# A change to a kernel

A Trainium2 kernel in raw Bass. Each change is traced through the code before it is run; then its result is given, and at the end why.

## The inputs

From the reference program:

~~~python
kernel_name = 'mk_seq_preln_d1_jaxref_r8_f6f91c'
~~~

The reference program's inputs, by name, type and shape:

~~~text
L0_attn_x: float32 [16, 256, 128]
L0_attn_Wd_q_w: float32 [128, 64]
L0_attn_Wd_q_b: float32 [64]
L0_attn_Wu_q_w: float32 [64, 128]
L0_attn_Wu_q_b: float32 [128]
L0_attn_Wq_r_w: float32 [64, 128]
L0_attn_Wq_r_b: float32 [128]
L0_attn_Wk_r_w: float32 [128, 128]
L0_attn_Wk_r_b: float32 [128]
L0_attn_Wd_kv_w: float32 [128, 64]
L0_attn_Wd_kv_b: float32 [64]
L0_attn_Wu_k_w: float32 [64, 128]
L0_attn_Wu_k_b: float32 [128]
L0_attn_Wu_v_w: float32 [64, 128]
L0_attn_Wu_v_b: float32 [128]
L0_attn_Wo_w: float32 [128, 128]
L0_attn_Wo_b: float32 [128]
L0_ffn_gate_w: float32 [128, 24]
L0_ffn_gate_b: float32 [24]
L0_ffn_w1: float32 [24, 128, 512]
L0_ffn_b1: float32 [24, 512]
L0_ffn_w2: float32 [24, 512, 128]
L0_ffn_b2: float32 [24, 128]
~~~

## The kernel

This version passes the check below. Parts that the changes do not touch are left out, as marked.

~~~python
from contextlib import ExitStack
import numpy as np
import concourse.bass as bass
from concourse import mybir
F32 = mybir.dt.float32
BF16 = mybir.dt.bfloat16
U32 = mybir.dt.uint32
I32 = mybir.dt.int32
ALU = mybir.AluOpType
ACT = mybir.ActivationFunctionType
AX = mybir.AxisListType
P = 128
NB, S, D = 16, 256, 128
H, HD = 16, 8
DQ = 64
NE, DF, TOPK = 24, 512, 2
FC = DF // P
QT = S // P
T = NB * S
NT = T // P
NG = 4
NQ = H // NG
NP = 3
VW = 32
KR = NP * NP * HD
SCALE = float(H + 2 * DQ) ** -0.5
EPS = 1e-5
REG = T + P
ROWW = D + 4
TILES = (TOPK * T + NE * (P - 1)) // P
# ... lines 31 to 38 stand in the diff
C_EXP = C_SIN + 2 * S
# ... lines 40 to 46 stand in the diff
W_O = W_KR + 2 * P
# ... lines 48 to 57 left out
def shape_constants():
# ... lines 59 to 70 left out
    for i in range(2):
        c[:, C_COS + i * S:C_COS + (i + 1) * S] = cos
        c[:, C_SIN + i * S:C_SIN + (i + 1) * S] = sin
    c[:, C_EXP:C_EXP + NE] = np.arange(NE)
# ... lines 75 to 80 stand in the diff
    return (TOPK * (P * t + p) + k).astype(np.uint32).reshape(P, NT * TOPK)
def build(nc, x_in, w_in, r_in, b2_in, w1_in, w2_in, c_in, rows_in, out):
    with ExitStack() as ctx:
        def sb(name, shape, dt=F32):
            return ctx.enter_context(nc.sbuf_tensor(name, shape, dt))
        def ps(name, shape):
            return ctx.enter_context(nc.psum_tensor(name, shape, F32))
        def sem(name):
# ... lines 89 to 94 stand in the diff
        consts = sb("consts", [P, NCONST])
# ... lines 96 to 98 left out
        w2 = sb("w2", [P, NE, FC, D])
        rows = sb("rows", [P, NT, TOPK], U32)
        top_all = sb("top_all", [P, NT, TOPK])
        tri16 = sb("tri16", [P, P], BF16)
# ... lines 103 to 109 stand in the diff
        rstd1 = sb("rstd1", [P, NT])
        shift1 = sb("shift1", [P, NT])
# ... lines 112 to 121 stand in the diff
        vm = [sb(f"vm{i}", [P, QT, H, VW]) for i in range(2)]
        mx = [sb(f"mx{i}", [P, QT, NG]) for i in range(2)]
        mrest = sb("mrest", [P, QT, NG])
# ... lines 125 to 130 stand in the diff
            "p (i z h s) -> p i z h s", i=2, z=2, h=H)
# ... lines 132 to 134 left out
        mv2 = sb("mv2", [P, QT, 2])
# ... lines 136 to 142 stand in the diff
        arg8 = sb("arg8", [P, QT, 8], U32)
        argf = sb("argf", [P, QT, TOPK])
        oh = sb("oh", [P, QT * TOPK, NE])
        chosen = sb("chosen", [P, QT, NE], BF16)
        rk = [sb(f"rk{i}", [P, QT + 1, NE]) for i in range(2)]
        ohrk = sb("ohrk", [P, QT * TOPK, NE])
        posf = sb("posf", [P, QT * TOPK])
        pos = sb("pos", [P, QT * TOPK], U32)
        count = sb("count", [P, 3, NE])
        counti = sb("counti", [P, NE], I32)
# ... lines 153 to 160 stand in the diff
        tin = [sb(f"tin{i}", [P, ROWW]) for i in range(SLOTS)]
        ridx = [sb(f"ridx{i}", [P, 1], U32) for i in range(SLOTS)]
# ... lines 163 to 170 left out
        pa = ps("pa", [P, 512])
        pm = ps("pm", [P, 512])
        pb = ps("pb", [P, 512])
# ... lines 174 to 181 left out
        ident = consts[:, C_ID:C_ID + P]
        mturn = pm[0:NP * NG, 0:S]
        IN_USE = 2 * H * S // DF
        SPREAD = 16 * (NP + 1)
        HALF = H // 2
        ld_x0, ld_id, ld_c, ld_w, ld_x, ld_r, ld_w1, ld_b2, ld_w2 = (sem(n) for n in (
            "ld_x0", "ld_id", "ld_c", "ld_w", "ld_x", "ld_r", "ld_w1", "ld_b2", "ld_w2"))
        set_v, set_p, bias_st = sem("set_v"), sem("set_p"), sem("bias_st")
        id_done = sem("id_done")
# ... lines 191 to 196 stand in the diff
        max_in = [sem(f"max_in{j}") for j in range(NQ)]
        part1_done, rest_done, part2_done, part3_done = sem("part1_done"), sem("rest_done"), sem("part2_done"), sem("part3_done")
        stored_parts, neg_st = sem("stored_parts"), sem("neg_st")
        spread_in = [sem(f"spread_in{i}") for i in range(2)]
        s2_full, exp_done, pv_full, norm_st = sem("s2_full"), sem("exp_done"), sem("pv_full"), sem("norm_st")
        ln1_st, rstd1_st, xn_done, xb_done = sem("ln1_st"), sem("rstd1_st"), sem("xn_done"), sem("xb_done")
        xT_full, xT_done, ct_full, ct_done = sem("xT_full"), sem("xT_done"), sem("ct_full"), sem("ct_done")
        r1_full, r1_done, r2_full, r2_done = sem("r1_full"), sem("r1_done"), sem("r2_full"), sem("r2_done")
        turn_st, qk_full, qk_done = sem("turn_st"), sem("qk_full"), sem("qk_done")
        v_full, vst_done, v_done = sem("v_full"), sem("vst_done"), sem("v_done")
        wo_full, x2_done, ln2_st, rstd2_st, xn2_done = sem("wo_full"), sem("x2_done"), sem("ln2_st"), sem("rstd2_st"), sem("xn2_done")
        shift1_st = sem("shift1_st")
# ... lines 209 to 215 stand in the diff
        tT_full, tT_done, ridx_done, w1_done = sem("tT_full"), sem("tT_done"), sem("ridx_done"), sem("w1_done")
        h_full, gelu_done, y_full, y_done = sem("h_full"), sem("gelu_done"), sem("y_full"), sem("y_done")
        back = [sem(f"back{i}") for i in range(NT // CHUNK)]
        weighed, summed, stored = sem("weighed"), sem("summed"), sem("stored")
        final = [sem(f"final{i}") for i in range(2)]
        def wait(eng, s, value):
            if isinstance(value, int) and value <= 0:
                return
            eng.wait_ge(s, value)
        def known_count(eng, value):
            return value if isinstance(value, int) else eng.compute_val(value)
        def wait_apart(eng, s, value):
            if isinstance(value, int):
                wait(eng, s, value)
                return
            value = known_count(eng, value)
# ... lines 232 to 243 stand in the diff
            for k in range(UNROLL):
                step(0, k)
# ... lines 246 to 259 left out
        def expert_of(eng, tile):
            return eng.value_load(table[0:1, 0, bass.ds(tile.n, 1)], min_val=0, max_val=NE - 1)
        class Held:
# ... lines 263 to 269 stand in the diff
            return (b, s, q + 2) if q < 2 else (b + 1, 1 - s, q - 2)
        def leads(held, q):
# ... lines 272 to 285 stand in the diff
            xv = x_in.rearrange("p (t d) -> p t d", t=NT)
            sp.dma_start(x_all[:, 0:2 * QT, :], xv[:, 0:2 * QT, :]).then_inc(ld_x0, 16)
            sp.dma_start(consts[:, 0:C_COS], c_in[:, 0:C_COS]).then_inc(ld_id, 16)
# ... lines 289 to 317 left out
            def add_maxima(m, s, j):
                turned = known_count(sp, m * NQ + (j + 1))
                wait(sp, mt_done, turned)
                sp.dma_start(qrows[s][KR:KR + NP, NG * j:NG * j + NG, :], mrow[j % 2][:, :]).then_inc(max_in[j], 16)
            def store_weighed(b):
# ... lines 323 to 351 stand in the diff
                if known and b < 2:
# ... lines 353 to 355 left out
                if known and NB - 4 <= b < NB:
# ... lines 357 to 370 stand in the diff
                spread_rows(0, 0, half)
            store_parts(1)
            add_maxima(0, 0, 0)
            spread_rows(1, 1, 0)
# ... lines 375 to 390 stand in the diff
                    return
                first = sp.value_load(table[0:1, 1, bass.ds(t.n, 1)], min_val=0, max_val=NE * REG)
                wait(sp, ridx_done, t.n - (SLOTS - 1))
                sp.dma_start(tin[t.slot][:, :], dispatched[bass.ds(first, P), :]).then_inc(tile_in[t.slot], 16)
# ... lines 395 to 407 left out
        def _(pe):
# ... lines 409 to 445 left out
            def x_turned(b):
                wait(pe, xn_done, b + 1)
                wait(pe, vst_done, b)
                for t in range(QT):
                    mm = nc.tensor.transpose(pb[:, t * P:(t + 1) * P], xn[:, t, :], ident)
                mm.then_inc(xT_full, 1)
# ... lines 452 to 462 left out
            def values(b):
                for t in range(QT):
                    mm = nc.tensor.matmul(pb[:, t * P:(t + 1) * P], ct[:, t * P:(t + 1) * P],
                                          wts[:, W_U + 4 * P:W_U + 5 * P], start=True, stop=True)
# ... lines 467 to 481 stand in the diff
                for t in range(QT):
                    mm = nc.tensor.matmul(pa[:, t * NE:(t + 1) * NE], xn2T[:, t * P:(t + 1) * P],
                                          wts[:, W_G:W_G + NE], start=True, stop=True)
# ... lines 485 to 490 stand in the diff
                nc.tensor.matmul(pa[:, NE:w], one16[:, :], chosen[:, 0, :], start=False, stop=False, skip_group_check=True)
                nc.tensor.matmul(pa[:, w:w + NE], one16[:, :], chosen[:, 0, :], start=False, stop=False, skip_group_check=True)
                nc.tensor.matmul(pa[:, w:w + NE], one16[:, :], chosen[:, 1, :], start=False, stop=True,
                                 skip_group_check=True).then_inc(rank_full, 1)
            def step(b, s):
                held = Held(b)
                for h in range(H):
# ... lines 498 to 501 left out
                    if held.attend:
# ... lines 503 to 541 stand in the diff
                x_turned(m)
                compress(m)
                pe.wait_ge(ct_done, m + 1)
                wait(pe, r1_done, m)
# ... lines 546 to 555 left out
            compress(2)
# ... lines 557 to 563 stand in the diff
            for j in range(2):
# ... lines 565 to 571 left out
            for i in range(2):
                mm = nc.tensor.transpose(pa[0:1, i * P:(i + 1) * P], place_[:, i:i + 1], ident)
# ... lines 574 to 605 left out
        def _(act):
# ... lines 607 to 626 left out
            def take_xT(b):
                wait(act, xT_full, b + 1)
                nc.scalar.copy(xnT[:, :], pb[:, 0:S]).then_inc(xT_done, 1)
            def take_ct(b):
                wait(act, ct_full, b + 1)
                nc.scalar.activation(ct[:, :], pb[:, 0:S], ACT.Identity, bias=wts[:, W_B:W_B + 1]).then_inc(ct_done, 1)
            def take_weighted(b):
                wait(act, pv_full, (b + 1) * H)
                wait(act, weighed_st, b * 16)
                nc.scalar.copy(weighed_sb[:, :, :], pv[:, :, :]).then_inc(pv_done, 1)
            def take_values(b):
# ... lines 638 to 659 stand in the diff
            def step(b, s):
                held = Held(b)
                for h in range(H):
                    q, g = divmod(h, NG)
                    if g == 3 and turns(held, q):
                        m, _, j = turning(b, s, q)
# ... lines 666 to 691 stand in the diff
            for m in range(2):
# ... lines 693 to 698 left out
            take_ct(2)
# ... lines 700 to 706 stand in the diff
            nc.scalar.activation(warm[:, :], gtmp[:, 1, 0:1], ACT.Gelu)
            act.wait_ge(table_done, 1)
            def tile_step(turn, k):
# ... lines 710 to 714 left out
                for c in range(FC):
                    last = nc.scalar.activation(hT[t.pair][:, c, :], hps[t.pair][:, :, :].rearrange("p a s -> p (a s)")[:, c * P:(c + 1) * P],
# ... lines 717 to 728 left out
        def _(dve):
# ... lines 730 to 749 left out
            def take_rotary(b, full, turn, col, done, free, bank):
# ... lines 751 to 754 left out
                nc.vector.tensor_tensor(turn[:, :], bank[:, :], consts[:, col:col + 2 * S], ALU.mult).then_inc(done, 1)
            def take_qk(b, bank):
                wait(dve, qk_full, b + 1)
# ... lines 758 to 772 stand in the diff
                wait(dve, xb_done, b + 1)
                xs = x_all[:, bass.ds(b * QT, QT), :]
                nc.vector.tensor_tensor(xs, pa[:, 0:S].rearrange("p (t d) -> p t d", t=QT), xs, ALU.add).then_inc(x2_done, 1)
            def row_stats(b):
                wait_apart(dve, x2_done, b + 1)
                for t in range(QT):
                    nc.vector.bn_stats(st2[:, t, :], x_all[:, bass.ds(b * QT + t, 1), :].rearrange("p o d -> p (o d)")).then_inc(ln2_st, 1)
            def row_means(b):
                wait_apart(dve, ln2_st, b * 2 * QT + QT)
                for t in range(QT):
                    nc.vector.bn_aggr(mv2[:, t, :], st2[:, t, :]).then_inc(ln2_st, 1)
# ... lines 784 to 788 left out
            def best_scores(b):
                wait_apart(dve, sc_done, b + 1)
                for t in range(QT):
                    nc.vector.max(top8[:, t, :], sc[:, t, :]).then_inc(top_st, 1)
            def best_experts(b):
                wait_apart(dve, top_st, b * TOP + 2)
                for t in range(QT):
                    nc.vector.max_index(arg8[:, t, :], top8[:, t, :], sc[:, t, :]).then_inc(top_st, 1)
                nc.vector.tensor_copy(top_all[:, bass.ds(b * QT, QT), :], top8[:, :, 0:TOPK]).then_inc(top_st, 1)
            def expert_numbers(b):
                wait(dve, top_st, b * TOP + 5)
                nc.vector.tensor_copy(argf[:, :, :], arg8[:, :, 0:TOPK]).then_inc(top_st, 1)
            def mark(b):
                wait(dve, top_st, b * TOP + 6)
                nc.vector.tensor_tensor(oh[:, :, :], argf[:, :, :].rearrange("p t k -> p (t k)")[:, :, None].broadcast_to([P, QT * TOPK, NE]),
                                        consts[:, None, C_EXP:C_EXP + NE].broadcast_to([P, QT * TOPK, NE]), ALU.is_equal).then_inc(top_st, 1)
            def mark_tokens(b):
                wait(dve, top_st, (b + 1) * TOP)
                wait(dve, rank_full, b)
                ov = oh[:, :, :].rearrange("p (t k) e -> p t k e", k=TOPK)
                nc.vector.tensor_tensor(chosen[:, :, :], ov[:, :, 0, :], ov[:, :, 1, :], ALU.add).then_inc(chosen_done, 1)
            POS = 3
            def next_rows(b, s):
                wait(dve, rank_full, b + 1)
                wait(dve, rank_done, b + 1)
                nc.vector.tensor_tensor(rk[s][:, :, :], pa[:, 0:(QT + 1) * NE].rearrange("p (t e) -> p t e", e=NE),
                                        rk[1 - s][:, QT:QT + 1, :].broadcast_to([P, QT + 1, NE]), ALU.add).then_inc(rank_done, 1)
            def choose_rows(b, s):
                wait(dve, rank_done, b + 2)
                nc.vector.tensor_tensor(ohrk[:, :, :].rearrange("p (t k) e -> p t k e", k=TOPK),
                                        oh[:, :, :].rearrange("p (t k) e -> p t k e", k=TOPK),
                                        rk[s][:, 0:QT, None, :].broadcast_to([P, QT, TOPK, NE]), ALU.mult).then_inc(pos_st, 1)
            def sum_rows(b):
                wait(dve, pos_st, b * POS + 1)
# ... lines 823 to 912 stand in the diff
            nc.vector.memset(own_columns(0, 0, 1), 1.0).then_inc(set_v, 1)
            normalise_x(0)
            nc.vector.memset(vm[1][:, :, :, :], 0.0).then_inc(set_v, 1)
            dve.wait_ge(ld_c, 16)
# ... lines 917 to 923 stand in the diff
                c = W_B + 1 + 3 * i
                nc.vector.tensor_scalar(biasqk[:, i, :], consts[:, C_COS:C_COS + S], wts[:, c + 1:c + 2], wts[:, c:c + 1],
                                        ALU.mult, ALU.add).then_inc(bias_st, 1)
# ... lines 927 to 945 left out
            nc.vector.tensor_tensor(brow[:, R_O:R_O + D], pb[:, 0:D], brow[:, R_O:R_O + D], ALU.add).then_inc(obias_st, 1)
# ... lines 947 to 950 left out
# ... lines 951 to 956 stand in the diff
            link(nc.vector.tensor_copy(count[:, 1, :], counti[:, :]))
# ... lines 958 to 1018 left out
        def _(pool):
# ... lines 1020 to 1054 left out
            def add_out_bias(b):
                wait_apart(pool, xn_done, b + 1)
                xs = x_all[:, bass.ds(b * QT, QT), :]
                nc.gpsimd.tensor_tensor(xs, xs, brow[:, None, R_O:R_O + D].broadcast_to([P, QT, D]), ALU.add).then_inc(xb_done, 1)
# ... lines 1059 to 1066 left out
            def third_part(b):
                wait(pool, part2_done, b + 1)
                nc.gpsimd.tensor_tensor(qkp[:, :, 2, :], rest[:, :].rearrange("p (z s) -> p z s", z=2),
                                        qkp[:, :, 1, :], ALU.subtract).then_inc(part3_done, 1)
            def give_values(b, s):
                wait_apart(pool, vst_done, b + 1)
# ... lines 1073 to 1093 stand in the diff
                    deviation_x(10 * QT, NT, 6)
                if held.attend:
                    split_maxima(*turning(b, s, 0)[::2])
                if held.project:
# ... lines 1098 to 1121 stand in the diff
            nc.gpsimd.memset(powers[:, 1, :], EPS).then_inc(set_p, 1)
# ... lines 1123 to 1126 left out
            deviation_x(0, 2 * QT, 0)
# ... lines 1128 to 1134 stand in the diff
                add_biases(m)
# ... lines 1136 to 1147 left out
            for j in range(2):
# ... lines 1149 to 1154 stand in the diff
                    return
# ... lines 1156 to 1186 left out
    w2 = a["ffn_w2"].reshape(NE, FC, P, D).transpose(2, 0, 1, 3).reshape(P, NE * FC * D)
# ... lines 1188 to 1197 left out
~~~

## The check

Each version is built for the chip and then run in the instruction-level simulator with its race detector on. The run must end, and the outputs must be finite and agree with the reference within bounds. A version can fail by a data race, a semaphore race, a deadlock, NaN or inf, wrong values, a read of memory that it has not written, or a refusal by the build. The simulator fills memory that was never written with NaN and refuses most reads of bytes that still belong to an earlier tile. The race detector takes semaphore waits and drains, with what follows from them, as order. Queue order serves between TensorE's matmuls and transposes, except in the row-tile case below; on another engine it does not order a compute instruction's write after an earlier compute instruction's read, whatever the distance. It also counts as data races, when nothing orders them, two engines on one PSUM bank and 32-partition quadrant, reads included; two matmuls from different row tiles of one tiling mode into one bank and quadrant; and two Pool instructions in which different Q7 cores both read or both write the same 16 partitions, the cores being counted from each operand's start partition. A wait on an engine's compute instruction covers its earlier compute instructions. Most reads of SBUF or PSUM bytes last written under another tensor's name are refused, padding included.

## Change 1, to the kernel above

~~~diff
--- before.py
+++ after.py
@@ -31,8 +31,8 @@
 UNROLL, SLOTS = 8, 8
 TILES = -(-TILES // UNROLL) * UNROLL
 CHUNK = 4
-PADR = 1 + QT
-PLAN = 13
+PADR = 16
+PADDED, PLAN = 4, 17
 C_ID, C_TRI, C_ONE = 0, P, 2 * P
 C_COS = 3 * P
 C_SIN = C_COS + 2 * S
@@ -40,7 +40,9 @@
 C_BASE = C_EXP + NE
 C_PART = C_BASE + NE
 C_PAD = C_PART + 1
-NCONST = C_PAD + 1
+C_OWN = C_PAD + 1
+C_STEP = C_OWN + 2 * NE
+NCONST = C_STEP + 2
 W_D = 0
 W_U = W_D + P
 W_KR = W_U + 5 * P
@@ -75,6 +77,11 @@
     c[:, C_BASE:C_BASE + NE] = np.arange(NE) * REG
     c[:, C_PART] = p
     c[:, C_PAD] = TOPK * T
+    for i in range(2):
+        n = i * P + p
+        own, left = n * PADR // P, n - NE * P // PADR
+        c[:, C_OWN + i * NE:C_OWN + (i + 1) * NE] = ROWW * (own[:, None] == np.arange(NE))
+        c[:, C_STEP + i] = ROWW * np.where(left < 0, n * PADR % P, NE * REG + PADR * left)
     return c
 def result_rows():
     p, t, k = np.ogrid[0:P, 0:NT, 0:TOPK]
@@ -89,6 +96,7 @@
             return ctx.enter_context(nc.semaphore(name))
         dispatched = nc.dram_tensor("dispatched", ((NE + 1) * REG, ROWW), F32, kind="Internal").ap()
         weighed_out = nc.dram_tensor("weighed_out", (2, P, S), F32, kind="Internal").ap()
+        inverse_out = nc.dram_tensor("inverse_out", (H, S), F32, kind="Internal").ap()
         parts_out = nc.dram_tensor("parts_out", (2, NP, D * S), BF16, kind="Internal").ap()
         results = nc.dram_tensor("results", (TOPK * T, D), F32, kind="Internal").ap()
         x_all = sb("x_all", [P, NT, D])
@@ -103,7 +111,9 @@
         one16 = sb("one16", [P, P], BF16)
         ident16 = sb("ident16", [P, P], BF16)
         powers = sb("powers", [P, 3, NT])
-        biasqk = sb("biasqk", [P, 2, S])
+        work = sb("work", [P, 10 * S])
+        turn1, turn2, qk, rest, biasqk = (work[:, 2 * S * i:2 * S * (i + 1)] for i in range(5))
+        biasqk = biasqk.rearrange("p (i s) -> p i s", i=2)
         st1 = sb("st1", [P, NT, 6])
         mv1 = sb("mv1", [P, NT, 2])
         ve1 = sb("ve1", [P, NT])
@@ -112,10 +122,6 @@
         xn = sb("xn", [P, QT, D])
         xnT = sb("xnT", [P, S])
         ct = sb("ct", [P, S])
-        turn1 = sb("turn1", [P, 2 * S])
-        turn2 = sb("turn2", [P, 2 * S])
-        qk = sb("qk", [P, 2 * S])
-        rest = sb("rest", [P, 2 * S])
         weighed_sb = sb("weighed_sb", [P, 2, S])
         qkp = sb("qkp", [P, 2, NP, S], BF16)
         vst = sb("vst", [P, QT, D])
@@ -125,6 +131,7 @@
         mxp = [sb(f"mxp{i}", [P, QT, NP, NG], BF16) for i in range(2)]
         mrow = [sb(f"mrow{i}", [NP * NG, S], BF16) for i in range(2)]
         pr = [sb(f"pr{i}", [P, NG, QT, S]) for i in range(2)]
+        few = sb("few", [P, H * S // P])
         sums = sb("sums", [P, S])
         outT = sb("outT", [P, S])
         spread = w2[:, :, :, :].rearrange("p e c d -> p (e c d)")[:, 0:2 * H * S].bitcast(BF16).rearrange(
@@ -136,7 +143,7 @@
         ve2 = sb("ve2", [P, QT])
         rstd2 = sb("rstd2", [P, QT])
         shift2 = sb("shift2", [P, QT])
-        pay = sb("pay", [P, QT, TOPK, ROWW])
+        pay = [sb(f"pay{i}", [P, QT, TOPK, ROWW]) for i in range(2)]
         xn2T = sb("xn2T", [P, S])
         sc = sb("sc", [P, QT, NE])
         top8 = sb("top8", [P, QT, 8])
@@ -153,8 +160,10 @@
         past = sb("past", [P, 2, NE])
         place_ = sb("place_", [P, 4])
         table = sb("table", [1, 2, P], I32)
-        ends = sb("ends", [1, NE], I32)
-        padt = qkp[:, :, :, :].rearrange("p z i s -> p (z i s)")[:, 0:2 * PADR * ROWW].bitcast(F32).rearrange("p (k w) -> p k w", k=PADR)
+        own_ends = sb("own_ends", [P, 2, NE])
+        firsts = sb("firsts", [P, 2, 2])
+        pad_rows = sb("pad_rows", [P, 2], U32)
+        padt = work[:, 0:PADR * ROWW].rearrange("p (k w) -> p k w", k=PADR)
         warm = sb("warm", [P, 1])
         gates = sb("gates", [P, NT, TOPK])
         gtmp = sb("gtmp", [P, 2, NT])
@@ -191,6 +200,7 @@
         pad_st = sem("pad_st")
         s1_full, max_done, split_st, split_done = sem("s1_full"), sem("max_done"), sem("split_st"), sem("split_done")
         weighed_st, nums_in, sums_in, shift_st = sem("weighed_st"), sem("nums_in"), sem("sums_in"), sem("shift_st")
+        few_in, inv_out = sem("few_in"), sem("inv_out")
         obias_full, obias_st = sem("obias_full"), sem("obias_st")
         mt_full, mt_done = sem("mt_full"), sem("mt_done")
         inv_st, pv_done = sem("inv_st"), sem("pv_done")
@@ -209,7 +219,7 @@
         x2T_full, x2T_done, gate_full, sc_done = sem("x2T_full"), sem("x2T_done"), sem("gate_full"), sem("sc_done")
         top_st, chosen_done, rank_full, rank_done = sem("top_st"), sem("chosen_done"), sem("rank_full"), sem("rank_done")
         pos_st, idx_done, sent = sem("pos_st"), sem("idx_done"), sem("sent")
-        plan_st, table_full, table_done, pads_out, ends_done = sem("plan_st"), sem("table_full"), sem("table_done"), sem("pads_out"), sem("ends_done")
+        plan_st, table_full, table_done, pads_out = sem("plan_st"), sem("table_full"), sem("table_done"), sem("pads_out")
         gate_st, gexp_done = sem("gate_st"), sem("gexp_done")
         tile_in = [sem(f"tile_in{i}") for i in range(SLOTS)]
         tile_out = [sem(f"tile_out{i}") for i in range(SLOTS)]
@@ -232,12 +242,12 @@
             eng.wait_ge(ld_c, 16)
             eng.wait_ge(s, value)
         def pipeline(eng, step):
-            step(0, 0)
-            step(1, 1)
-            with eng.Fori(0, (NB - 6) // 2) as i:
+            for b in range(4):
+                step(b, b % 2)
+            with eng.Fori(0, (NB - 8) // 2) as i:
                 for odd in range(2):
-                    step(i * 2 + (2 + odd), odd)
-            for b in range(NB - 4, NB + 2):
+                    step(i * 2 + (4 + odd), odd)
+            for b in range(NB - 4, NB + 4):
                 step(b, b % 2)
         def tile_pipeline(eng, step):
             turns = TILES // UNROLL
@@ -263,7 +273,7 @@
             def __init__(self, b):
                 known = isinstance(b, int)
                 self.attend, self.lead, self.project, self.prepare = (not known or b + i < NB for i in range(4))
-                self.route, self.send = (not known or 0 <= b - i < NB for i in (1, 2))
+                self.weigh, self.mix, self.route, self.send = (not known or 0 <= b - i < NB for i in (1, 2, 3, 4))
         def leading(b, s, q):
             return (b, s, q + 3) if q < 1 else (b + 1, 1 - s, q - 1)
         def turning(b, s, q):
@@ -272,14 +282,6 @@
             return held.attend if q < 1 else held.lead
         def turns(held, q):
             return held.attend if q < 2 else held.lead
-        SP_PADS = NE // 2
-        def pad(eng, first, last):
-            eng.wait_ge(ends_done, 1)
-            with eng.Fori(0, (last - first) // 4) as i:
-                for k in range(4):
-                    end = eng.value_load(ends[0:1, bass.ds(i * 4 + (first + k), 1)], min_val=0, max_val=NE * REG - PADR * P)
-                    eng.dma_start(dispatched[bass.ds(end, PADR * P), :].rearrange("(p k) w -> p k w", p=P),
-                                  padt).then_inc(pads_out, 16)
         block = ctx.enter_context(nc.Block())
         @block.sync
         def _(sp):
@@ -323,29 +325,39 @@
                 done, read = known_count(sp, b + 1), known_count(sp, b * 16)
                 wait(sp, pv_done, done)
                 wait(sp, nums_in, read)
+                wait(sp, few_in, read)
+                sp.dma_start(weighed_out.rearrange("r p s -> p r s"), weighed_sb[:, :, :]).then_inc(weighed_st, 16)
+            def weighed_rows():
+                return weighed_out.rearrange("r (c i x) s -> (r c i) (x s)", c=NG, i=2)
+            def load_few(b):
+                stores, stored_inv = known_count(sp, (b + 1) * 16), known_count(sp, b * 16)
+                wait(sp, weighed_st, stores)
+                wait(sp, inv_out, stored_inv)
+                sp.dma_start(few[:, :], weighed_rows()[:, 0:S].rearrange("n (k w) -> n k w", k=HD)).then_inc(few_in, 16)
+            def store_inverse(b):
+                done, read = known_count(sp, b + 1), known_count(sp, b * 16)
+                wait(sp, inv_st, done)
                 wait(sp, sums_in, read)
-                sp.dma_start(weighed_out.rearrange("r p s -> p r s"), weighed_sb[:, :, :]).then_inc(weighed_st, 16)
+                sp.dma_start(inverse_out.rearrange("n (k w) -> n k w", k=HD), few[:, :]).then_inc(inv_out, 16)
             def load_weighed(b):
                 stores, used = known_count(sp, (b + 1) * 16), known_count(sp, b)
                 wait(sp, weighed_st, stores)
+                wait(sp, wo_full, used)
+                sp.dma_start(outT[:, :], weighed_rows()[:, S:(HD + 1) * S]).then_inc(nums_in, 16)
+                wait(sp, inv_out, stores)
                 wait(sp, norm_st, used)
-                rows_out = weighed_out.rearrange("r (c i x) s -> (r c i) (x s)", c=NG, i=2)
-                sp.dma_start(sums[:, :], rows_out[:, None, 0:S].broadcast_to([H, HD, S])).then_inc(sums_in, 16)
-                wait(sp, wo_full, used)
-                sp.dma_start(outT[:, :], rows_out[:, S:(HD + 1) * S]).then_inc(nums_in, 16)
+                sp.dma_start(sums[:, :], inverse_out[:, None, :].broadcast_to([H, HD, S])).then_inc(sums_in, 16)
             def step(b, s):
                 held = Held(b)
                 known = isinstance(b, int)
                 if held.lead and not (known and b == 0):
                     spread_rows(b + 1, 1 - s, 1)
-                if held.route:
+                if held.weigh:
                     store_weighed(b - 1)
                 if held.attend:
                     add_maxima(*turning(b, s, 0))
-                if held.route:
-                    load_weighed(b - 1)
-                if held.attend:
-                    add_maxima(*turning(b, s, 1))
+                if held.weigh:
+                    load_few(b - 1)
                 if held.project and not (known and b < 2):
                     e = (b - 2) * (NE // (NB - 4))
                     sp.dma_start(w1[:, bass.ds(e, NE // (NB - 4)), 0:DF], w1v[:, bass.ds(e, NE // (NB - 4)), :]).then_inc(ld_w1, 16)
@@ -357,14 +369,26 @@
                     n = (NE - IN_USE) // 4
                     e = IN_USE + n * (b - (NB - 4))
                     sp.dma_start(w2[:, e:e + n, :, :], w2v[:, e:e + n, :, :]).then_inc(ld_w2, 16)
+                if held.attend:
+                    add_maxima(*turning(b, s, 1))
+                if held.weigh:
+                    store_inverse(b - 1)
                 if held.project:
                     store_parts(b + 2)
                 if held.lead:
                     add_maxima(*turning(b, s, 2))
+                if held.weigh:
+                    load_weighed(b - 1)
+                if known and b == NB:
+                    second_weights(0, IN_USE)
                 if held.project:
                     spread_rows(b + 2, s, 0)
                 if held.lead:
                     add_maxima(*turning(b, s, 3))
+            def second_weights(first, last):
+                sp.wait_ge(s2_full, NB * H)
+                for e in range(first, last, 4):
+                    sp.dma_start(w2[:, e:e + 4, :, :], w2v[:, e:e + 4, :, :]).then_inc(ld_w2, 16)
             sp.wait_ge(neg_st, 2)
             store_parts(0)
             for half in range(2):
@@ -375,16 +399,9 @@
             add_maxima(0, 0, 1)
             spread_rows(1, 1, 1)
             pipeline(sp, step)
-            def second_weights(first, last):
-                for e in range(first, last, 4):
-                    sp.dma_start(w2[:, e:e + 4, :, :], w2v[:, e:e + 4, :, :]).then_inc(ld_w2, 16)
-            sp.wait_ge(s2_full, NB * H)
-            second_weights(0, IN_USE // 2)
-            pad(sp, 0, SP_PADS)
-            sp.dma_start(dispatched[NE * REG:NE * REG + P, :], padt[:, 0, :]).then_inc(pads_out, 16)
-            second_weights(IN_USE // 2, IN_USE)
             sp.wait_ge(table_done, 1)
             sp.wait_ge(sent, QT * TOPK * 16 * NB)
+            sp.wait_ge(pads_out, 32)
             def step(turn, k):
                 t = Tile(turn, k, 0)
                 if not t.real:
@@ -467,15 +484,16 @@
                 mm.then_inc(v_full, 1)
             def project_out(b):
                 wait(pe, norm_st, b + 1)
-                wait(pe, rank_done, b + 1)
+                wait(pe, sc_done, b)
                 for t in range(QT):
                     mm = nc.tensor.matmul(pa[:, t * P:(t + 1) * P], outT[:, t * P:(t + 1) * P],
                                           wts[:, W_O:W_O + P], start=True, stop=True)
                 mm.then_inc(wo_full, 1)
             def x2_turned(b, s):
                 wait(pe, xn2_done, b + 1)
+                wait(pe, rank_done, b + 1)
                 for t in range(QT):
-                    mm = nc.tensor.transpose(pa[:, t * P:(t + 1) * P], pay[:, t, 0, 0:D], ident)
+                    mm = nc.tensor.transpose(pa[:, t * P:(t + 1) * P], pay[s][:, t, 0, 0:D], ident)
                 mm.then_inc(x2T_full, 1)
             def gate(b):
                 wait(pe, x2T_done, b + 1)
@@ -485,6 +503,7 @@
                 mm.then_inc(gate_full, 1)
             def rank(b):
                 wait(pe, chosen_done, b + 1)
+                wait(pe, x2_done, min(b + 2, NB) if isinstance(b, int) else b + 2)
                 w = QT * NE
                 nc.tensor.matmul(pa[:, 0:w], tri16[:, :], chosen[:, :, :].rearrange("p t e -> p (t e)"),
                                  start=True, stop=False, skip_group_check=True)
@@ -503,39 +522,38 @@
                         pass2(b, s, h)
                     if g == 2 and turns(held, q):
                         turn_max(*turning(b, s, q))
-                    if held.send and (q, g) == (1, 1):
-                        rank(b - 2)
-                    if held.prepare and (q, g) == (2, 1):
-                        x_turned(b + 3)
-                    if q == 0 and g == 1 and held.route:
+                    if h == 1 and held.weigh:
                         for t in range(QT):
                             weigh(b - 1, 1 - s, NQ - 1, t)
                     if q > 0 and g % 2 == 1 and held.attend:
                         weigh(b, s, q - 1, g // 2)
                     if held.project:
-                        if (q, g) == (0, 0):
+                        if h == 0:
                             wait(pe, r1_done, b + 3)
                             rotary(b + 2, 1, r2_full, pb)
-                        elif (q, g) == (0, 3):
+                        elif h == 3:
                             wait(pe, r2_done, b + 3)
                             plain(b + 2, pb)
-                        elif (q, g) == (1, 1):
+                        elif h == 6:
                             wait(pe, qk_done, b + 3)
                             values(b + 2)
                     if held.prepare:
-                        if (q, g) == (2, 2):
+                        if h == 8:
+                            x_turned(b + 3)
+                        elif h == 10:
                             compress(b + 3)
-                        elif (q, g) == (3, 1):
+                        elif h == 13:
                             wait(pe, ct_done, b + 4)
                             rotary(b + 3, 0, r1_full, pb)
-                    if held.send:
-                        if (q, g) == (0, 0):
+                    if held.mix:
+                        if h == 4:
+                            project_out(b - 2)
+                        elif h == 12:
+                            x2_turned(b - 2, s)
+                        elif h == 14:
                             gate(b - 2)
-                    if held.route:
-                        if (q, g) == (2, 2):
-                            project_out(b - 1)
-                        elif (q, g) == (3, 3):
-                            x2_turned(b - 1, 1 - s)
+                    if held.route and h == 8:
+                        rank(b - 3)
             pe.wait_ge(ld_id, 16)
             pe.wait_ge(ld_w, 32)
             for m in range(2):
@@ -557,7 +575,7 @@
             pe.wait_ge(ct_done, 3)
             pe.wait_ge(r1_done, 2)
             rotary(2, 0, r1_full, pb)
-            pe.wait_ge(set_v, 7)
+            pe.wait_ge(set_v, 8)
             pe.wait_ge(id_done, 1)
             for h in range(NG):
                 pass1(0, 0, h)
@@ -638,22 +656,23 @@
                 wait(act, v_full, b + 1)
                 wait(act, v_done, b)
                 nc.scalar.copy(vst[:, :, :], pb[:, 0:S].rearrange("p (t d) -> p t d", t=QT)).then_inc(vst_done, 1)
-            def normalise_x(b):
+            def normalise_x(b, t):
                 if isinstance(b, int) and b < 5:
                     act.wait_ge(shift1_st, 6)
                 wait_apart(act, xT_full, b)
-                for t in range(QT):
-                    last = nc.scalar.activation(xn[:, t, :], x_all[:, bass.ds(b * QT + t, 1), :].rearrange("p o d -> p (o d)"),
-                                                ACT.Identity, bias=shift1[:, bass.ds(b * QT + t, 1)],
-                                                scale=rstd1[:, bass.ds(b * QT + t, 1)])
-                last.then_inc(xn_done, 1)
-            def normalise_rows(b):
-                wait_apart(act, sent, b * (QT * TOPK * 16))
+                last = nc.scalar.activation(xn[:, t, :], x_all[:, bass.ds(b * QT + t, 1), :].rearrange("p o d -> p (o d)"),
+                                            ACT.Identity, bias=shift1[:, bass.ds(b * QT + t, 1)],
+                                            scale=rstd1[:, bass.ds(b * QT + t, 1)])
+                if t == QT - 1:
+                    last.then_inc(xn_done, 1)
+            def normalise_rows(b, s, t):
+                if t == 0:
+                    wait_apart(act, sent, (b - 1) * (QT * TOPK * 16))
                 wait_apart(act, shift_st, (b + 1) * 2)
-                for t in range(QT):
-                    last = nc.scalar.activation(pay[:, t, :, 0:D], x_all[:, bass.ds(b * QT + t, 1), :].broadcast_to([P, TOPK, D]),
-                                                ACT.Identity, bias=shift2[:, t:t + 1], scale=rstd2[:, t:t + 1])
-                last.then_inc(xn2_done, 1)
+                last = nc.scalar.activation(pay[s][:, t, :, 0:D], x_all[:, bass.ds(b * QT + t, 1), :].broadcast_to([P, TOPK, D]),
+                                            ACT.Identity, bias=shift2[:, t:t + 1], scale=rstd2[:, t:t + 1])
+                if t == QT - 1:
+                    last.then_inc(xn2_done, 1)
             def take_x2T(b):
                 wait(act, x2T_full, b + 1)
                 nc.scalar.copy(xn2T[:, :], pa[:, 0:S]).then_inc(x2T_done, 1)
@@ -666,26 +685,27 @@
                         take_maxima(m, j)
                     if held.attend:
                         exponents(b, h)
-                    if held.route and (q, g) == (3, 2):
-                        normalise_rows(b - 1)
-                    if held.route and (q, g) == (3, 3) and not (isinstance(b, int) and b == NB):
-                        take_x2T(b - 1)
+                    if held.prepare:
+                        if h < QT:
+                            normalise_x(b + 3, h)
+                        elif h == 9:
+                            take_xT(b + 3)
+                        elif h == 11:
+                            take_ct(b + 3)
                     if held.project:
-                        if (q, g) == (1, 0):
+                        if h == 5:
                             first_part(b + 2)
-                        elif (q, g) == (1, 3):
+                        elif h == 7:
                             take_values(b + 2)
+                        elif h == 8:
                             second_part(b + 2)
-                    if held.prepare:
-                        if (q, g) == (0, 0):
-                            normalise_x(b + 3)
-                        elif (q, g) == (2, 1):
-                            take_xT(b + 3)
-                        elif (q, g) == (2, 3):
-                            take_ct(b + 3)
-                    if held.route:
-                        if (q, g) == (0, 2):
-                            take_weighted(b - 1)
+                    if held.weigh and h == 2:
+                        take_weighted(b - 1)
+                    if held.mix:
+                        if 9 <= h < 9 + QT:
+                            normalise_rows(b - 2, s, h - 9)
+                        elif h == 13:
+                            take_x2T(b - 2)
             act.wait_ge(ld_id, 16)
             nc.scalar.copy(ident16[:, :], ident).then_inc(id_done, 1)
             act.wait_ge(ld_w, 32)
@@ -700,7 +720,6 @@
             take_maxima(0, 0)
             take_maxima(0, 1)
             pipeline(act, step)
-            pad(act, SP_PADS, NE)
             act.wait_ge(gate_st, 1)
             nc.scalar.activation(gtmp[:, 1, :], gtmp[:, 0, :], ACT.Exp).then_inc(gexp_done, 1)
             act.wait_ge(gexp_done, 1)
@@ -758,15 +777,12 @@
                 wait(dve, turn_st, (b + 1) * 2)
                 wait(dve, rest_done, b)
                 nc.vector.tensor_tensor(qk[:, :], bank[:, :], turn1[:, :], ALU.add).then_inc(qk_done, 1)
-            INV = 4
-            def invert_sums(b, t):
-                if t == 0:
-                    wait(dve, sums_in, (b + 1) * 16)
-                some = sums[:, t * S // INV:(t + 1) * S // INV]
-                nc.vector.reciprocal(some, some).then_inc(inv_st, 1)
+            def invert_sums(b):
+                wait(dve, few_in, (b + 1) * 16)
+                nc.vector.reciprocal(few[:, :], few[:, :]).then_inc(inv_st, 1)
             def normalise_out(b):
                 wait(dve, nums_in, (b + 1) * 16)
-                wait(dve, inv_st, (b + 1) * INV)
+                wait(dve, sums_in, (b + 1) * 16)
                 nc.vector.tensor_tensor(outT[:, :], outT[:, :], sums[:, :], ALU.mult).then_inc(norm_st, 1)
             def take_out(b):
                 wait(dve, wo_full, b + 1)
@@ -823,90 +839,64 @@
                 nc.vector.tensor_reduce(posf[:, :], ohrk[:, :, :], AX.X, ALU.add).then_inc(pos_st, 1)
             def place(b):
                 wait(dve, pos_st, b * POS + 2)
+                wait_apart(dve, sent, b * (QT * TOPK * 16))
                 nc.vector.tensor_copy(pos[:, :], posf[:, :]).then_inc(pos_st, 1)
-            def make_padding():
-                dve.wait_ge(stored_parts, NB * 16)
-                nc.vector.memset(padt, 0.0).then_inc(pad_st, 1)
-                dve.wait_ge(pad_st, 1)
-                nc.vector.tensor_copy(padt[:, :, D].bitcast(U32),
-                                      consts[:, C_PAD:C_PAD + 1].broadcast_to([P, PADR])).then_inc(pad_st, 1)
-            def mark_ends(s):
-                dve.wait_ge(pad_st, 2)
-                dve.wait_ge(rank_done, NB)
-                nc.vector.tensor_copy(ends[:, :], rk[s][0:1, QT, :]).then_inc(ends_done, 1)
             def step(b, s):
                 held = Held(b)
                 for h in range(H):
                     q, g = divmod(h, NG)
-                    straight = isinstance(b, int) and b >= NB
                     if isinstance(b, int) and b == 0 and q < 2 and g == 0:
                         stats_x((10 + 3 * q) * QT, (13 + 3 * q) * QT)
-                    if held.project and (q, g) == (1, 0):
-                        take_qk(b + 2, pb)
-                    if held.route and (q, g) == (3, 0):
-                        row_means(b - 1)
                     if leads(held, q):
                         m, ms, j = leading(b, s, q)
                         maximum(m, ms, j, g)
-                    if held.send:
-                        if (q, g) == (0, 0):
+                    if held.project:
+                        if h == 1:
+                            take_rotary(b + 2, r2_full, turn2, C_SIN, r2_done, False, pb)
+                        elif h == 4:
+                            take_qk(b + 2, pb)
+                    if held.prepare and h == 14:
+                        take_rotary(b + 3, r1_full, turn1, C_COS, r1_done, True, pb)
+                    if held.weigh and h == 10:
+                        invert_sums(b - 1)
+                    if held.mix:
+                        if h == 3:
+                            normalise_out(b - 2)
+                        elif h == 5:
+                            take_out(b - 2)
+                        elif h == 6:
+                            row_stats(b - 2)
+                        elif h == 7:
+                            row_means(b - 2)
+                        elif h == 15:
                             gate_scores(b - 2)
-                        elif (q, g) == (0, 1):
-                            best_scores(b - 2)
-                        elif (q, g) == (0, 2):
-                            best_experts(b - 2)
-                        elif (q, g) == (0, 3):
-                            expert_numbers(b - 2)
-                        elif (q, g) == (1, 1):
-                            next_rows(b - 2, s)
-                            if straight:
-                                if b == NB:
-                                    mark_ends(s)
-                                choose_rows(b - 2, s)
-                                sum_rows(b - 2)
-                                place(b - 2)
-                        elif (q, g) == (1, 2) and not straight:
-                            sum_rows(b - 2)
-                    if held.project:
-                        if (q, g) == (0, 1):
-                            take_rotary(b + 2, r2_full, turn2, C_SIN, r2_done, False, pb)
-                    if held.prepare and (q, g) == (3, 2):
-                        take_rotary(b + 3, r1_full, turn1, C_COS, r1_done, True, pb)
                     if held.route:
-                        if (q, g) == (2, 0):
-                            invert_sums(b - 1, 0)
-                            invert_sums(b - 1, 1)
-                        elif (q, g) == (2, 1):
-                            invert_sums(b - 1, 2)
-                            invert_sums(b - 1, 3)
-                        elif (q, g) == (2, 3):
-                            take_out(b - 1)
-                    if held.send:
-                        if (q, g) == (0, 3):
-                            mark(b - 2)
-                        elif (q, g) == (1, 1) and not straight:
-                            choose_rows(b - 2, s)
-                        elif (q, g) == (1, 2) and not straight:
-                            place(b - 2)
-                    if isinstance(b, int) and b == NB - 1 and (q, g) == (2, 0):
-                        make_padding()
-                    if held.send and (q, g) == (0, 3):
-                        mark_tokens(b - 2)
-                    if held.route:
-                        if (q, g) == (2, 1):
-                            normalise_out(b - 1)
-                        elif (q, g) == (2, 3):
-                            row_stats(b - 1)
-                        elif (q, g) == (3, 3) and isinstance(b, int) and b == NB:
-                            dve.wait_ge(x2T_full, NB)
-                            nc.vector.tensor_copy(xn2T[:, :], pa[:, 0:S]).then_inc(x2T_done, 1)
+                        if h == 0:
+                            best_scores(b - 3)
+                        elif h == 2:
+                            best_experts(b - 3)
+                        elif h == 3:
+                            expert_numbers(b - 3)
+                        elif h == 5:
+                            mark(b - 3)
+                        elif h == 6:
+                            mark_tokens(b - 3)
+                        elif h == 9:
+                            next_rows(b - 3, 1 - s)
+                        elif h == 10:
+                            choose_rows(b - 3, 1 - s)
+                        elif h == 11:
+                            sum_rows(b - 3)
+                        elif h == 12:
+                            place(b - 3)
             links = [0]
             def link(ins):
                 links[0] += 1
                 ins.then_inc(plan_st, 1)
                 dve.wait_ge(plan_st, links[0])
             nc.vector.memset(vm[0][:, :, :, :], 0.0).then_inc(set_v, 1)
-            nc.vector.memset(pay[:, :, :, D:ROWW], 0.0).then_inc(set_v, 1)
+            nc.vector.memset(pay[0][:, :, :, D:ROWW], 0.0).then_inc(set_v, 1)
+            nc.vector.memset(pay[1][:, :, :, D:ROWW], 0.0).then_inc(set_v, 1)
             dve.wait_ge(ld_x0, 16)
             stats_x(0, 2 * QT)
             dve.wait_ge(set_v, 1)
@@ -917,7 +907,7 @@
             nc.vector.tensor_copy(tri16[:, :], consts[:, C_TRI:C_TRI + P]).then_inc(set_v, 1)
             nc.vector.tensor_copy(one16[:, :], consts[:, C_ONE:C_ONE + P]).then_inc(set_v, 1)
             nc.vector.tensor_copy(rk[1][:, QT, :], consts[:, C_BASE:C_BASE + NE]).then_inc(rank_done, 1)
-            dve.wait_ge(set_v, 4)
+            dve.wait_ge(set_v, 5)
             nc.vector.memset(own_columns(1, 0, 1), 1.0).then_inc(set_v, 1)
             dve.wait_ge(ld_w, 32)
             for i in range(2):
@@ -951,6 +941,11 @@
             pipeline(dve, step)
             after = rk[(NB - 1) % 2][:, QT, :]
             dve.wait_ge(rank_done, NB + 1)
+            link(nc.vector.tensor_tensor(own_ends[:, :, :], after[:, None, :].broadcast_to([P, 2, NE]),
+                                         consts[:, C_OWN:C_OWN + 2 * NE].rearrange("p (i e) -> p i e", i=2), ALU.mult))
+            link(nc.vector.tensor_reduce(firsts[:, 0, :], own_ends[:, :, :], AX.X, ALU.add))
+            link(nc.vector.tensor_tensor(firsts[:, 1, :], firsts[:, 0, :], consts[:, C_STEP:C_STEP + 2], ALU.add))
+            link(nc.vector.tensor_copy(pad_rows[:, :], firsts[:, 1, :]))
             link(nc.vector.tensor_tensor(count[:, 0, :], after, consts[:, C_BASE:C_BASE + NE], ALU.subtract))
             link(nc.vector.tensor_scalar(counti[:, :], count[:, 0, :], float(P - 1), None, ALU.add))
             link(nc.vector.tensor_scalar(counti[:, :], counti[:, :], 7, None, ALU.arith_shift_right))
@@ -1073,21 +1068,34 @@
                 wait_apart(pool, pv_full, (b - 1) * H)
                 nc.gpsimd.tensor_copy(own_columns(s, 1, HD),
                                       vst[:, :, :].rearrange("p t (n i d) -> p (t n) i d", n=H // 2, i=2)).then_inc(v_done, 1)
-            def send(b, s):
-                wait_apart(pool, sent, b * (QT * TOPK * 16))
-                nc.gpsimd.tensor_copy(pay[:, :, :, D].bitcast(U32),
-                                      rows[:, bass.ds(b * QT, QT), :]).then_inc(idx_done, 1)
-                wait(pool, idx_done, b + 1)
-                if isinstance(b, int) and b == NB - 1:
-                    pool.wait_ge(pads_out, 16 * (NE + 1))
-                wait_apart(pool, pos_st, (b + 1) * 3)
-                wait_apart(pool, xn2_done, b + 1)
-                for t in range(QT):
-                    for k in range(TOPK):
-                        n = t * TOPK + k
-                        nc.gpsimd.indirect_dma_start(
-                            dispatched, bass.IndirectOffsetOnAxis(ap=pos[:, n:n + 1], axis=0),
-                            pay[:, t, k, :], None).then_inc(sent, 16)
+            def send(b, s, t):
+                if t == 0:
+                    wait_apart(pool, sent, (b - 1) * (QT * TOPK * 16))
+                    nc.gpsimd.tensor_copy(pay[s][:, :, :, D].bitcast(U32),
+                                          rows[:, bass.ds(b * QT, QT), :]).then_inc(idx_done, 1)
+                    wait(pool, idx_done, b + 1)
+                    wait_apart(pool, pos_st, (b + 1) * 3)
+                    wait_apart(pool, xn2_done, b + 1)
+                for k in range(TOPK):
+                    n = t * TOPK + k
+                    nc.gpsimd.indirect_dma_start(
+                        dispatched, bass.IndirectOffsetOnAxis(ap=pos[:, n:n + 1], axis=0),
+                        pay[s][:, t, k, :], None).then_inc(sent, 16)
+            def send_padding():
+                pool.wait_ge(plan_st, PADDED)
+                pool.wait_ge(pad_st, 2)
+                windows = dispatched.rearrange("r (w o) -> (r w) o", o=1)
+                for i in range(2):
+                    nc.gpsimd.indirect_dma_start(
+                        windows, bass.IndirectOffsetOnAxis(ap=pad_rows[:, i:i + 1], axis=0),
+                        padt.rearrange("p k w -> p (k w)"), None).then_inc(pads_out, 16)
+            def make_padding():
+                pool.wait_ge(part2_done, NB)
+                pool.wait_ge(part3_done, NB)
+                nc.gpsimd.memset(padt, 0.0).then_inc(pad_st, 1)
+                pool.wait_ge(pad_st, 1)
+                nc.gpsimd.tensor_copy(padt[:, :, D].bitcast(U32),
+                                      consts[:, C_PAD:C_PAD + 1].broadcast_to([P, PADR])).then_inc(pad_st, 1)
             def step(b, s):
                 held = Held(b)
                 if isinstance(b, int) and b == 1:
@@ -1098,24 +1106,27 @@
                     sum_turns(b + 2)
                 if held.lead:
                     give_values(b + 1, 1 - s)
+                if held.send:
+                    send(b - 4, s, 1)
                 if held.attend:
                     split_maxima(*turning(b, s, 1)[::2])
                 if held.project:
                     leave(b + 2)
+                    add_out_bias(b + 2)
                 if held.lead:
                     split_maxima(*turning(b, s, 2)[::2])
+                if held.mix:
+                    deviation_rows(b - 2)
                 if held.project:
                     third_part(b + 2)
-                if held.send:
-                    send(b - 2, s)
-                if held.project:
-                    add_out_bias(b + 2)
                 if held.lead:
                     split_maxima(*turning(b, s, 3)[::2])
                 if held.route:
-                    deviation_rows(b - 1)
+                    send(b - 3, 1 - s, 0)
                 if held.prepare:
                     add_biases(b + 3)
+                if isinstance(b, int) and b == NB - 1:
+                    make_padding()
             def minus_one(i):
                 nc.gpsimd.memset(spread[64:96, i, 1, :, :].rearrange("p h s -> p (h s)"), -1.0).then_inc(neg_st, 1)
             nc.gpsimd.memset(powers[:, 0, :], -0.5).then_inc(set_p, 1)
@@ -1128,7 +1139,7 @@
             pool.wait_ge(shift1_st, 2)
             minus_one(1)
             pool.wait_ge(neg_st, 2)
-            pool.wait_ge(set_v, 7)
+            pool.wait_ge(set_v, 8)
             pool.wait_ge(ld_r, 16)
             pool.wait_ge(bias_st, 4)
             for m in range(2):
@@ -1149,6 +1160,7 @@
                 split_maxima(0, j)
             pool.wait_ge(ld_x, 32)
             pipeline(pool, step)
+            send_padding()
             def tile_step(turn, k):
                 t = Tile(turn, k, -1)
                 if not t.real:
~~~

### Trace

1. Hunks in order.
   - Constants: `PADR` 3→16, `PADDED=4`, `PLAN` 13→17, `C_OWN`/`C_STEP` tables, 50 more `consts` columns.
   - Buffers: DRAM `inverse_out`; one `work` tensor holding `turn1, turn2, qk, rest, biasqk`; `few`; `pay` doubled; `own_ends`, `firsts`, `pad_rows`; `padt` moves from `qkp` to `work`.
   - Semaphores: `few_in`, `inv_out` new, `ends_done` gone.
   - `pipeline` runs b=0..19; `Held` gains `weigh`, `mix`, and later `route`, `send`; `pad` is removed.
   - SP: few/inverse path, `second_weights` at b=16, `pads_out` wait.
   - PE: `pa`/`pb` users rescheduled with new waits. ACT: split normalisations. DVE: reciprocal on `few`, new slots, four plan links, `set_v` 8. Pool: split `send`, `make_padding`, `send_padding`.

2. Pipeline range. Peeled b=0..3, then (16-8)//2=4 trips give b=4..11, then 12..19. Inside the loop every flag is true: b-4≥0 and b+3≤14. At b=19 only `send(15, s, 1)` remains. Every batch is covered once.

3. Parities. `normalise_rows(b-2, s)` and `x2_turned(b-2, s)` use `pay[s]`; `send(b-3, 1-s, 0)` and `send(b-4, s, 1)` match each batch's parity. `next_rows(b-3, 1-s)`: b=3 has s=1, writes `rk[0]` from `rk[1]`, which holds `C_BASE`. Batch 15 writes `rk[1]`, and `after = rk[(NB - 1) % 2]` is `rk[1]`.

4. Can different increments meet the relaxed wait on `sent`, (b-1)*64? By `send(b, s, 0)`, batch b-1's DMAs may be in flight. The Trainium skill warns that two DMAs sharing a semaphore can fill each other's count. But `place(b-1)` waits `sent` ≥ (b-1)*64, and `send(b-1, ., 0)` waits `pos_st` ≥ 3b before issuing. So batch b-1 is issued only after batches up to b-2 have wholly landed. The value (b-1)*64 is exact for b-2, in `send` and in `normalise_rows`. `place(b)` waits b*64 before batch b exists, which also protects `pos` against the DMAs reading it.

5. Does that wait deadlock? `place(b-3)` at DVE h=12 needs `send(b-4, s, 1)`. Pool issues it after the first `split_maxima`, `sum_turns` (DVE h=1) and `give_values` (PE h=1). `normalise_rows(b-2)` at ACT h=9 needs batch b-4 as well, issued at the same early place. Closed.

6. `pa` over a step: `project_out(b-2)` h=4, `take_out` h=5, `rank(b-3)` h=8, `next_rows` h=9, `x2_turned(b-2)` h=12, `take_x2T` h=13, `gate` h=14, `gate_scores` h=15.
   - `project_out(m)` waits `sc_done` m, so `gate_scores(m-1)` is over.
   - `rank(m)` waits `x2_done` m+2, which is `take_out(m+1)`, in the same step. The last, m=15, uses min(17,16)=16.
   - `x2_turned(m)` waits `rank_done` m+1: one initial increment plus `next_rows(m-1)`.
   - `gate` waits `x2T_done`.
   No two engines meet on the bank. The rank matmuls' `start` flags are unchanged; a transpose or gate before them cannot fall inside the group.

7. `pb`: `x_turned(b+3)` at h=8 waits `vst_done` b+3, incremented by `take_values(b+2)` at ACT h=7. The `rotary`, `plain` and `values` matmuls wait `r1_done`, `r2_done`, `qk_done`, `ct_done` as printed. ACT h=7 does not need PE h=8.

8. Reused DVE scratch. `sc` is rewritten by `gate_scores(m)`; its last reader is `best_experts(m-1)`. The gate chain includes `x2_turned(m)` waiting `rank_done` m+1, incremented after that reader on DVE, and a wait covers earlier instructions. `ohrk`, `posf`, `rk` are covered by the `rank_done` and `pos_st` waits. `oh` is rewritten by `mark` behind a `top_st` wait on `expert_numbers`, later than the old `choose_rows`. `rstd2`/`shift2`: the next batch's statistics pass through `project_out`'s `sc_done` wait, hence through the earlier `xn2_done`.

9. Inverse path. `weighed_rows()` is [16, 4096]; its first 256 columns split as [16, 8, 32] are 128×32, the shape of `few`. `store_inverse` writes the same order to `inverse_out`, whose broadcast [16, 8, 256] fills `sums`, so `normalise_out` multiplies by the inverse sums.
   `load_few(m)` waits `inv_out` 16m before overwriting `few`; `store_inverse(m)` waits `inv_st` m+1 and `sums_in` 16m. `load_weighed(m)` waits `wo_full` m for `outT`, `inv_out` 16(m+1) for the source and `norm_st` m for `sums`. `store_weighed` waits both readers, `nums_in` and `few_in`. The old dependence on `sums_in` there is rightly gone, since `sums` reads `inverse_out`.

10. SP order at step b: `load_weighed(b-1)` needs `wo_full` b-1, from PE h=4, and `norm_st` b-1, from DVE h=3, whose loads were issued in step b-1. `invert_sums(b-1)` at h=10 needs only the early `load_few`. No cycle appears. At b=16, `second_weights` first waits `s2_full` 256, so pass 2 has finished with the `spread` alias.

11. `padt` takes 16*132=2112 of 2560 `work` columns, overlapping `biasqk` by 64. Is anything still read? Batch 15's last `add_biases` is at b=12, `third_part` at b=13. `make_padding` at b=15 waits `part2_done` 16 and `part3_done` 16. Those cover ACT's reads, DVE's `take_qk` through the part chain, and Pool's own earlier reads. The memset and copy are separated by `pad_st`, and `send_padding` waits 2. All bytes are under the name `work`; Pool touches SBUF only.

12. Padding indices. n=0..191 give own=n//8 and step ROWW*(16n mod 128): eight runs of 16 rows, exactly 128 after each expert's end. n=192..255 fill rows NE*REG to NE*REG+1023, inside the extra REG=4224 rows. The largest product is below 25*4224*132=13,939,200, under 2^24, so fp32 is exact. An end is at most base+4096, so 128 more rows fit REG=4224. Tiles read at most 127 beyond an end. Real rows lie below the ends, so unordered sends do not overlap the pads. The fallback tile at NE*REG is written too.

13. `pad_rows` is link four and Pool waits `plan_st` 4. Links 13+4=17 match `PLAN`. SP waits `pads_out` 32 for both DMAs and all of `sent` before loading tiles. `windows` makes each row one element, so indices count elements while each source row is 2112 long. Whether the builder demands equal row lengths is not printed, and the Trainium skill does not say; no verdict can rest on it.

14. `set_v`: vm0, pay0, pay1, own0, vm1 make 5, tri16 and one16 make 7, own1 makes 8. The waits 5 and 8 agree. Both `pay` tails are zeroed before Pool's sends.

15. Space: `work` replaces equal bytes. Growth is 2112 (`pay`) + 200 + 128 + 192 + 24 − 96 = 2560 bytes per partition before padding. The total cannot be formed from the printed lines.

16. Weighing: no printed line yields a race, cycle or wrong index. The riskiest new access is the padding scatter through `windows`, with its reuse of `work`. It is closed by `pool.wait_ge(part3_done, NB)`, `pool.wait_ge(plan_st, PADDED)` and SP's `pads_out` 32. What remains is a builder refusal over the scatter's shape or over space. The forecast is a pass.

Verdict before the run: it passes the check (chance of passing: 80 in 100).

### Result

The version passed the check. It also gave the right result on a Trainium2 chip.

## Why change 1 passed

A near version failed with a data race:

~~~text
RaceCondition: Single-core race (core 0)
WRITE(pos) without proper synchronization with prior op READ(pos) that updates sent to 16, but this WRITE only waited on sent >= 0.
Prior Instruction I-8496 :  PL DMACopy out=[dt.float32@dispatched_set:[[132, 105600], [1, 132]]] in=[dt.float32@pay0_set:[[528, 128], [1, 132]], dt.uint32@pos_set:[[4, 128], [1, 1]], R[Pool_last_index_8494]] queue=qPoolDynamic mode=Copy oob_is_err=True cce_op=AluOpType.bypass single_packet=False ant_dge_precooked=False  update:S[sent]+=16
Current Instruction I-6901 : DVE TensorCopy wait:S[pos_st]>=R[DVE_tmp_6898] out=[dt.uint32@pos_set:[[4, 128], [1, 4]]] in=[dt.float32@posf_set:[[4, 128], [1, 4]]]  update:S[pos_st]++1
~~~

From that version to this one:

~~~diff
--- before.py
+++ after.py
@@ -840,4 +840,5 @@
             def place(b):
                 wait(dve, pos_st, b * POS + 2)
+                wait_apart(dve, sent, b * (QT * TOPK * 16))
                 nc.vector.tensor_copy(pos[:, :], posf[:, :]).then_inc(pos_st, 1)
             def step(b, s):
~~~

The place easiest to break is `pos`, a single buffer that `send`'s indirect DMAs read and `place` rewrites.

In the kernel before the change, `place` had no wait of its own on `sent`. `normalise_rows(b)` waited for `sent` b*64, and `place(b)` followed it through `xn2_done`, `x2_turned`, the gate and the scores. Doubling `pay` relaxes that wait to (b-1)*64, which leaves batch b-1's DMAs possibly in flight. The added `wait_apart(dve, sent, b * (QT * TOPK * 16))` in `place` restores the order.

Without it, the near version reported DVE's WRITE(pos) against READ(pos) by Pool's DMACopy, with `sent >= 0`. The pair is likely batch 0's first scatter (`sent` to 16) and `place(1)`.

The same wait keeps the relaxed ones exact. Batch b-1 is issued only after `place(b-1)` has seen (b-1)*64, so that count can only mean that batches up to b-2 have landed. The deciding rule is the Trainium skill's DMA page: only the full completion count shows that a transfer is finished.

The padding scatter is held by `plan_st` 4, `pad_st` 2 and SP's `pads_out` 32.

The trace in hindsight. The forecast was right. Step 4 decided it: `place(b)` waits b*64, "which also protects `pos` against the DMAs reading it", the race that the near version shows. It did not say what protected `pos` before. Recounted: 64 per batch, 2112 of 2560 columns with 64 overlapped, 13,939,200, `set_v` 8, growth 2560 bytes. Steps 5, 7 and 8 lean partly on left-out bodies (`sum_turns`, the remaining `pb` waits, `deviation_rows`), and step 12's fallback tile on left-out lines. The result settles the open doubts of steps 13 and 15: the builder takes the `windows` scatter, and the space fits.

To carry over. When a payload buffer is doubled and its reuse wait is relaxed by one batch, list the single buffers that the same DMAs read, here the index tile, and check that each rewrite still waits for the full completion count that the old wait supplied indirectly.
